# A change to a kernel

A Trainium2 kernel in raw Bass. Each change is traced through the code before it is run; then its result is given, and at the end why.

## The inputs

From the reference program:

~~~python
kernel_name = 'mk_gnn_ffn_d2_gnn_r8_f85f87'
~~~

The reference program's inputs, by name, type and shape:

~~~text
x: float32 [6250, 256]
src: int32 [200000]
dst: int32 [200000]
L0_gnn_W: float32 [256, 8, 32]
L0_gnn_att_src: float32 [8, 32]
L0_gnn_att_dst: float32 [8, 32]
L0_gnn_bias: float32 [256]
L0_ffn_gamma: float32 [256]
L0_ffn_beta: float32 [256]
L0_ffn_Wr: float32 [256, 8]
L0_ffn_br: float32 [8]
L0_ffn_W1: float32 [8, 256, 512]
L0_ffn_b1: float32 [8, 512]
L0_ffn_W2: float32 [8, 512, 256]
L0_ffn_b2: float32 [8, 256]
L1_gnn_W_f: float32 [128, 256]
L1_gnn_W_b: float32 [128, 256]
L1_gnn_bias_param: float32 [256]
L1_ffn_gate_w: float32 [256, 8]
L1_ffn_gate_b: float32 [8]
L1_ffn_w1: float32 [8, 256, 1024]
L1_ffn_b1: float32 [8, 1024]
L1_ffn_w2: float32 [8, 1024, 256]
L1_ffn_b2: float32 [8, 256]
~~~

## The kernel

This version passes the check below. Parts that the changes do not touch are left out, as marked.

~~~python
from contextlib import ExitStack
import concourse.bass as bass
from concourse import mybir
F32 = mybir.dt.float32
BF16 = mybir.dt.bfloat16
I32 = mybir.dt.int32
ALU = mybir.AluOpType
ACT = mybir.ActivationFunctionType
AX = mybir.AxisListType
P = 128
EPS = 1e-5
NEG_BIG = -1.0e38
CH = 16
ZCOLS = 1024
SUB = 2
STEPS = 8
TILES = STEPS * SUB
# ... lines 18 to 26 left out
class Shapes:
    def __init__(self, x, src, gat_W, w1, w2):
        self.N, self.D = x.shape
        self.E = src.shape[0]
        self.H = gat_W.shape[1]
        self.HD = gat_W.shape[2]
# ... lines 33 to 38 left out
        self.HW = self.HD + 1
        self.W = self.H * self.HW + 1
# ... lines 41 to 55 left out
class Core:
    def __init__(self, nc, ctx):
        self.nc, self.ctx = nc, ctx
# ... lines 59 to 68 left out
    def sb(self, ctx, name, shape, dt=F32):
        return ctx.enter_context(self.nc.sbuf_tensor(name, shape, dt))
    def ps(self, ctx, name, shape, dt=F32):
        return ctx.enter_context(self.nc.psum_tensor(name, shape, dt))
# ... lines 73 to 85 left out
class RoundTable:
    def __init__(self, nc, engine, row, depth, lag, top):
        self.nc, self.engine, self.row, self.depth, self.lag, self.top = nc, engine, row, depth, lag, top
        self.at = {}
    def fetch(self, i):
# ... lines 91 to 93 left out
        _, values = self.nc.values_load_multi_w_load_instructions(
            self.row[:, bass.ds(start + skip, n)], engines=(self.engine,), min_val=0, max_val=self.top,
            skip_runtime_bounds_check_because="the table's rows were clamped to their range when they were built")
# ... lines 97 to 126 left out
def setup(k, S, ins, C):
# ... lines 128 to 130 left out
    ch = k.sem("setup_chain")
    tr = k.sem("wfb_transposed")
    with ExitStack() as ctx:
# ... lines 134 to 139 left out
        pt = k.ps(ctx, "wfb_ps", [P, 4, P])
# ... lines 141 to 143 left out
        loads = [
            *[(C.waug[:, t, 0:S.W - 1].rearrange("p (h c) -> p h c", c=S.HW)[:, :, 0:S.HD],
# ... lines 146 to 169 left out
        def _(dve):
            c = Chain(dve, ch)
            dve.wait_ge(io, 3)
            c.mark(dve.tensor_copy(C.iota[:, :], ii[:, :]))
            c.mark(dve.tensor_scalar(C.ident[:, :], tri_i[:, :], 0.0, None, ALU.is_equal))
# ... lines 175 to 181 left out
            for a in range(2):
                for t in range(2):
                    heads = C.waug[:, t, 0:S.W - 1].rearrange("p (h c) -> p h c", c=S.HW)
                    own = heads[:, :, S.HD] if a == 0 else C.waug[:, t, S.W - 1:S.W - 1 + S.H]
                    prod = tmp[:, :].rearrange("p (h d) -> p h d", h=S.H)
                    c.link(dve.tensor_tensor(prod, heads[:, :, 0:S.HD],
                                             att[:, a, :].rearrange("p (h d) -> p h d", h=S.H), ALU.mult))
# ... lines 189 to 192 left out
        def _(pe):
            pe.wait_ge(ch, 7)
            pe.wait_ge(ld, 16 * len(loads))
            for t in range(2):
                for a in range(2):
                    last = pe.transpose(pt[:, 2 * t + a, :], wraw[:, a, t * P:(t + 1) * P], C.ident[:, :])
            last.then_inc(tr, 1)
def project_nodes(k, S, C, tag, x_res, rhs, n_out, out_sb, xn_all=None, load_x=None, affine=None, zeroed=()):
# ... lines 201 to 215 left out
    with ExitStack() as ctx:
# ... lines 217 to 224 left out
        pt = k.ps(ctx, f"{tag}_pt", [P, 2, 512])
        po = k.ps(ctx, f"{tag}_po", [P, 2, 512])
# ... lines 227 to 249 left out
        def _(dve):
            if load_x is not None:
                dve.wait_ge(xl, 1 + 16 * (S.NT // GROUP + 1))
            def group(g, first):
                for r in range(passes):
# ... lines 255 to 268 left out
                    for j in range(GROUP):
# ... lines 270 to 274 left out
                        dve.tensor_scalar(dst, src[j], mv[:, r, j, 0:1], rs[:, r, j:j + 1],
                                          ALU.subtract, ALU.mult).then_inc(ln, 1)
                        if last and affine:
                            dve.wait_ge(ln, at + (head + 3 * j + 1))
                            dve.tensor_tensor(dst, dst, affine[0][:, :], ALU.mult).then_inc(ln, 1)
# ... lines 280 to 309 left out
        def _(pe):
            def group(g, first):
                def transpose(j):
                    pe.wait_ge(ln, g * ops + (before_last + head + (j + 1) * per_row))
                    if j >= 2:
                        pe.wait_ge(tc, g * GROUP + (j - 1))
                    for c in range(2):
                        last = pe.transpose(pt[:, j % 2, c * P:(c + 1) * P], xn[:, j, c * P:(c + 1) * P],
                                            C.ident[:, :])
                    last.then_inc(tp, 1)
# ... lines 320 to 360 left out
def edge_lists(k, S, ins, T):
# ... lines 362 to 369 left out
    ch = k.sem("edge_lists_chain")
    st = k.sem("edge_lists_stored")
    with ExitStack() as ctx:
# ... lines 373 to 408 left out
        def _(sp):
# ... lines 410 to 412 left out
            def rows(dram, a):
                return dram.rearrange("(g p) c -> p g c", p=P)[:, :, a * BLK:(a + 1) * BLK]
            stores = [(4, rows(T.gat, 0), sf[:, :, :]), (5, rows(T.gat, 1), df[:, :, :]),
                      (7, T.hi[:, :], hi[:, :]), (7, T.lo[:, :], lo[:, :]),
                      (10, rows(T.gat, 2), fs[:, :, :]), (10, rows(T.gat, 3), fe[:, :, :]),
                      (10, rows(T.gnn, 0), val[:, :, :]), (10, rows(T.gnn, 1), low[:, :, :])]
            for n, out, data in stores:
                sp.wait_ge(ch, n)
# ... lines 421 to 423 left out
        def _(dve):
            c = Chain(dve, ch)
# ... lines 426 to 434 left out
            dve.wait_ge(ch, 3)
            c.mark(dve.tensor_copy(hi[:, :], flat(hi_i)))
            c.mark(dve.scalar_tensor_tensor(out=lo[:, :], in0=flat(hi_i), scalar=-float(P), in1=flat(si),
                                            op0=ALU.mult, op1=ALU.add))
            c.mark(dve.scalar_tensor_tensor(out=flat(low), in0=flat(hi_i), scalar=-float(P), in1=flat(si),
                                            op0=ALU.mult, op1=ALU.add))
            c.mark(dve.scalar_tensor_tensor(out=val[:, :, :], in0=di[:, :, own], scalar=float(S.NT), in1=hi_i[:, :, :],
                                            op0=ALU.mult, op1=ALU.add))
            dve.tensor_scalar(flat(fs), flat(fs), NEG_BIG, None, ALU.mult)
            c.mark(dve.tensor_scalar(flat(fe), flat(fe), NEG_BIG, None, ALU.mult))
def edge_tables(k, S, C, ins, T):
    nc = k.nc
    NB, NJ, NQ, SG = S.BLOCKS, S.BATCHES, S.SUPER, S.SG
    GS = P // STEPS
    ld = k.sem("block_ends_loaded")
    ch = k.sem("units_chain")
# ... lines 451 to 470 left out
    with ExitStack() as ctx:
# ... lines 472 to 510 left out
        pw = k.ps(ctx, "unit_rows_ps", [P, 4, 512])
        pg = k.ps(ctx, "vrow_ps", [P, 2, NQ])
        px = k.ps(ctx, "step_sources_ps", [P, SUB, P])
        pt = k.ps(ctx, "codes_ps", [P, 2, 4, P])
# ... lines 515 to 571 left out
        def _(dve):
            c = Chain(dve, ch)
# ... lines 574 to 577 left out
            c.link(dve.tensor_tensor(rep[:, 0, :], rep[:, 0, :], rep[:, 1, :], ALU.mult))
            c.link(dve.tensor_scalar(rep[:, 1, :], C.wiota[0:UNITS, 0:1].to_broadcast([UNITS, P]), 0.0, None,
# ... lines 580 to 601 left out
            def place(m, groups, block_of, shared):
                for j in range(groups):
                    c.link(dve.tensor_scalar(cmp[:, :], wide[:, m, 0, :], kn[:, j:j + 1], 0.0, ALU.is_le, ALU.add,
                                             accum_out=block_of[:, j:j + 1]))
                    c.link(dve.tensor_tensor_reduce(out=junk[:, :], in0=cmp[:, :], in1=wide[:, m, 1, :], scale=1.0,
                                                    scalar=0.0, op0=ALU.mult, op1=ALU.add,
# ... lines 608 to 614 left out
            c.link(dve.tensor_scalar(s0[:, :], sw[:, :], float(P), None, ALU.mult))
# ... lines 616 to 621 left out
            c.link(dve.tensor_scalar(gc[:, :], g[:, :], float(S.CODES), None, ALU.mult))
# ... lines 623 to 632 left out
            c.link(dve.tensor_scalar(node[:, :], pg[:, 0, :], float(QUAD), quad[:, 0:1], ALU.mult, ALU.add))
# ... lines 634 to 638 left out
            c.link(dve.scalar_tensor_tensor(out=C.vlocal[:, :], in0=w_f[:, :], scalar=-float(P), in1=node[:, :],
                                            op0=ALU.mult, op1=ALU.add))
        @block.tensor
        def _(pe):
# ... lines 643 to 650 left out
            for j in range(SG):
# ... lines 652 to 654 left out
                for t in range(SUB):
                    last = pe.transpose(px[:, t, :], sr[:, j, 0, t, :], C.ident[:, :])
                last.then_inc(xp, 1)
            for j in range(NJ):
# ... lines 659 to 661 left out
                for a in range(2):
                    for t in range(2):
                        last = pe.transpose(pt[:, j % 2, 2 * a + t, :], vr[:, j, a, t * P:(t + 1) * P], C.ident[:, :])
                last.then_inc(tp, 1)
            pe.wait_ge(gl, 16)
            pe.matmul(pg[:, 0, :], rep[:, 0, :], gT[:, :], start=True, stop=True)
            pe.matmul(pg[:, 1, :], rep[:, 1, :], gT[:, :], start=True, stop=True).then_inc(gv, 1)
        @block.scalar
        def _(act):
            for j in range(SG):
                act.wait_ge(xp, j + 1)
                nc.scalar.copy(sx[:, j, :, :].rearrange("p k t -> p t k"), px[:, :, :]).then_inc(xc, 1)
            for j in range(NJ):
                act.wait_ge(tp, j + 1)
                for a in range(2):
                    last = nc.scalar.copy(co[:, j, a, :].rearrange("p (u t) -> p t u", t=2),
                                          pt[:, j % 2, 2 * a:2 * a + 2, :])
                last.then_inc(tc, 1)
def gat_edges(k, S, C, T, acc):
    nc = k.nc
    H, HD, HW, W, NT = S.H, S.HD, S.HW, S.W, S.NT
    NB = S.BATCH
    RING = 4
    FEATS = W - 1
    TH = TILES * H
    PIECES = 3
    HALF = TILES // 2
    PART = TILES // 4
    CHAIN = 9
    io = k.sem("gat_iota")
    cn = k.sem("gat_constants_ready")
    wt = k.sem("gat_windows_loaded")
    li = k.sems("gat_sources_loaded", RING)
    lg = k.sems("gat_flags_loaded", RING)
    lt = k.sems("gat_targets_loaded", 2)
    ga = k.sems("gat_rows_gathered", RING)
    ot = k.sem("gat_onehot_T_ready")
    tp = k.sem("gat_onehot_turned")
    oc = k.sem("gat_onehot_copied")
    pv = k.sem("gat_dst_terms_ready")
    vr = k.sem("gat_dst_terms_read")
    us = k.sem("gat_src_terms_packed")
    xt = k.sem("gat_src_terms_turned")
    ct = k.sem("gat_tile_totals_ready")
    cm = k.sem("gat_tile_totals_moved")
    cs = k.sem("gat_tile_carries_ready")
    ce = k.sem("gat_tile_carries_moved")
    mx = k.sem("gat_maxima_ready")
    mt = k.sem("gat_maxima_turned")
    eq = k.sem("gat_exponents_ready")
    ex = k.sem("gat_numerators_ready")
    ms = k.sem("gat_messages_ready")
    rp = k.sem("gat_rescale_ready")
    rs = k.sem("gat_window_rescaled")
    sc = k.sem("gat_step_summed")
    ad = k.sem("gat_step_added")
    ch = k.sem("gat_exponent_chain")
    with ExitStack() as ctx:
        tab = k.sb(ctx, "gat_windows", [1, S.SG * P], I32)
        idx = k.sb(ctx, "gat_sources", [P, RING, TILES], I32)
        fl = k.sb(ctx, "gat_flags", [TH, RING, 2, P])
        lst = k.sb(ctx, "gat_least", [H, RING, 2, TILES])
        loc = k.sb(ctx, "gat_targets", [P, 2, TILES * P], BF16)
        g = k.sb(ctx, "gat_rows", [P, RING, TILES, W])
        oT = k.sb(ctx, "gat_onehot_T", [P, TILES, P], BF16)
        o = k.sb(ctx, "gat_onehot", [P, RING, TILES, P])
        id_b = k.sb(ctx, "gat_ident_bf", [P, P], BF16)
        sel_i = k.sb(ctx, "gat_select_int", [P, TILES], I32)
        tsel = k.sb(ctx, "gat_tile_select", [TH, TILES])
        esel = k.sb(ctx, "gat_head_select", [TH, H])
        eselT = k.sb(ctx, "gat_head_select_T", [H, TH])
        minus = k.sb(ctx, "gat_minus_one", [1, FEATS])
        run = k.sb(ctx, "gat_running", [TH, 2, P])
        rhs = k.sb(ctx, "gat_tile_totals", [TH, 2, TILES])
        cb = k.sb(ctx, "gat_tile_carries", [H, 2, 2, TILES + 1])
        pp = k.sb(ctx, "gat_previous", [H, 1])
        car = k.sb(ctx, "gat_carries", [TH, 2])
        junk = k.sb(ctx, "gat_junk", [TH, 2, TILES])
        u = k.sb(ctx, "gat_src_terms", [P, TH])
        v = k.sb(ctx, "gat_dst_terms", [P, TILES, H])
# ... lines 742 to 749 stand in the diff
        po = k.ps(ctx, "gat_sum_ps", [P, 2, 512])
        block = ctx.enter_context(nc.Block())
        A_TOT, A_CAR, A_PREV, A_RES = 0, 2 * TILES, 4 * TILES, 4 * TILES + H
        def until(eng, sem, value):
            if not isinstance(value, int) or value > 0:
                eng.wait_ge(sem, value)
        def rounds(eng, slot, tail):
            for n in range(RING):
                slot(n, 0, n)
            with eng.Fori(1, NB // RING) as i:
                for a in range(RING):
                    slot(i * RING + a, i, RING + a)
            for n in range(NB, NB + tail):
                slot(n, n // RING, n)
        def windows(engine, first, n):
            _, values = nc.values_load_multi_w_load_instructions(
                tab[0:1, bass.ds(first, n)], engines=(engine,), min_val=0, max_val=NT - 1,
                skip_runtime_bounds_check_because="the windows were clamped to their range when they were built")
            return values
        @block.sync
        def _(sp):
            sp.dma_start(tab[:, :], T.window.rearrange("(b k) -> b k", b=1)).then_inc(wt, 16)
            def slot(n, i, a):
                b = a % RING
                if a >= RING:
                    sp.wait_ge(ga[b], i * (16 * TILES))
                    sp.nop(nofuse=True)
                sp.dma_start(idx[:, b, :], T.idx[bass.ds(n, 1), :, :].rearrange("a p t -> p (a t)")).then_inc(li[b], 16)
                if a >= RING:
                    sp.wait_ge(mx, n - (RING - 1))
                    sp.nop(nofuse=True)
                rows = T.flags[bass.ds(n * TILES, TILES), :]
                sp.dma_start(fl[:, b, :, :].rearrange("p a e -> p (a e)"), rows.unsqueeze(1).to_broadcast([TILES, H, 2 * P]))\
                  .then_inc(lg[b], 16)
                sp.dma_start(lst[:, b, :, :], T.least[:, bass.ds(n * TILES, TILES)].partition_broadcast(H)).then_inc(lg[b], 16)
                if a >= 2:
                    sp.wait_ge(ot, n - 1)
                    sp.nop(nofuse=True)
                sp.dma_start(loc[:, b % 2, :], T.local[bass.ds(n * STEPS, STEPS), :].rearrange("k e -> (k e)").partition_broadcast(P))\
                  .then_inc(lt[b % 2], 16)
            rounds(sp, slot, 0)
        @block.gpsimd
        def _(pool):
            pool.iota(sel_i[:, :], pattern=[[H, TILES]], base=0, channel_multiplier=-1).then_inc(io, 1)
            def slot(n, i, a):
                b = a % RING
                pool.wait_ge(li[b], i * 16 + 16)
                pool.nop(nofuse=True)
                if a >= RING:
                    pool.wait_ge(sc, n * STEPS - STEPS * (RING - 1))
                    pool.nop(nofuse=True)
                for t in range(TILES):
                    pool.indirect_dma_start(
                        out=g[:, b, t, :], out_offset=None, in_=T.h[:, :],
                        in_offset=bass.IndirectOffsetOnAxis(ap=idx[:, b, t:t + 1], axis=0)).then_inc(ga[b], 16)
            rounds(pool, slot, 0)
        @block.scalar
        def _(act):
            def src_terms(k, i, a):
                b = a % RING
                act.wait_ge(ga[b], i * (16 * TILES) + 16 * TILES)
                nc.scalar.copy(u[:, :].rearrange("p (t h) -> p t h", h=H),
                               g[:, b, :, 0:FEATS].rearrange("p t (h c) -> p t h c", c=HW)[:, :, :, HD]).then_inc(us, 1)
# ... lines 813 to 818 stand in the diff
            def onehots(n, a):
                b = a % RING
                if a >= RING:
                    act.wait_ge(sc, n * STEPS - STEPS * (RING - 1))
                for c in range(2):
                    act.wait_ge(tp, n * 2 + (c + 1))
                    nc.scalar.copy(o[:, b, c * HALF:(c + 1) * HALF, :], pT[:, c, :, :]).then_inc(oc, 1)
            def slot(n, i, a):
                if 1 <= a <= NB:
                    src_terms(n - 1, i - (1 if a % RING == 0 else 0), a - 1)
                    numerators(n - 1, a - 1)
                if a < NB:
                    onehots(n, a)
            rounds(act, slot, 1)
        @block.vector
        def _(dve):
            dve.wait_ge(io, 1)
            dve.tensor_copy(run[:, 0, 0:TILES], sel_i[:, :]).then_inc(cn, 1)
            dve.memset(cb[:, :, :, :], NEG_BIG).then_inc(cn, 1)
            dve.memset(z[:, :], 0.0).then_inc(cn, 1)
            dve.memset(q[:, :], 0.0).then_inc(cn, 1)
            dve.memset(minus[:, :], -1.0).then_inc(cn, 1)
            dve.tensor_copy(id_b[:, :], C.ident[:, :]).then_inc(cn, 1)
            dve.memset(acc[:, :, :], 0.0).then_inc(cn, 1)
            dve.wait_ge(cn, 7)
            dve.tensor_scalar(tsel[:, :], run[:, 0, 0:TILES], 0.0, None, ALU.is_le).then_inc(cn, 1)
            dve.tensor_scalar(run[:, 1, 0:TILES], run[:, 0, 0:TILES], -float(H), None, ALU.is_gt).then_inc(cn, 1)
            dve.wait_ge(cn, 9)
            dve.tensor_tensor(tsel[:, :], tsel[:, :], run[:, 1, 0:TILES], ALU.mult).then_inc(cn, 1)
            dve.wait_ge(cn, 10)
# ... lines 849 to 862 stand in the diff
            def carries(k, a):
                b, m = a % RING, a % 2
                if not isinstance(k, int) or k > 0:
                    dve.wait_ge(cs, k)
                dve.wait_ge(cm, k + 1)
                old = cb[:, 1 - m, 0, TILES:TILES + 1]
                dve.tensor_copy(cb[:, m, 0, 0:1], old)
                dve.tensor_tensor(pp[:, :], old, fl[0:H, b, 0, 0:1], ALU.add)
                dve.tensor_tensor_scan(cb[:, m, 0, 1:TILES + 1], lst[:, b, 0, :], pH[0:H, A_TOT:A_TOT + TILES], old,
                                       ALU.add, ALU.max)
                dve.tensor_tensor_scan(cb[:, m, 1, 0:TILES][:, ::-1], lst[:, b, 1, ::-1],
                                       pH[0:H, A_TOT + TILES:A_TOT + 2 * TILES][:, ::-1], NEG_BIG,
                                       ALU.add, ALU.max).then_inc(cs, 1)
            def maxima(k, a):
                b = a % RING
                dve.wait_ge(ce, k + 1)
                for n in range(2):
                    dve.tensor_tensor_reduce(out=junk[:, n, :], in0=pH[:, A_CAR + n * TILES:A_CAR + (n + 1) * TILES],
# ... lines 881 to 887 stand in the diff
            def exponents(k, a):
                dve.wait_ge(pv, k + 1)
                dve.tensor_reduce(v[:, :, :], pV[:, :, :, :].rearrange("p t s h -> p t h s"), AX.X, ALU.add).then_inc(vr, 1)
# ... lines 891 to 897 stand in the diff
                                         op0=ALU.mult, op1=ALU.max).then_inc(ch, 1)
                dve.wait_ge(ch, k * CHAIN + 9)
                until(dve, ex, k)
                dve.tensor_tensor(q[:, 0:TH], z[:, 0:TH], z[:, TH:2 * TH], ALU.subtract)
                dve.tensor_tensor(q[0:1, TH:], z[0:1, 2 * TH:], z[0:1, TH:TH + H], ALU.subtract).then_inc(eq, 1)
            def messages(j, a, n):
                b = a % RING
                if n == 0:
# ... lines 906 to 912 stand in the diff
                dve.wait_ge(rp, j + 1)
                until(dve, ad, j * STEPS)
                rows = window(w)[:, 0:FEATS]
                dve.scalar_tensor_tensor(out=rows, in0=pH[:, A_RES:A_RES + FEATS], scalar=1.0, in1=rows,
                                         op0=ALU.add, op1=ALU.mult).then_inc(rs, 1)
            def add(j, s, w):
                dve.wait_ge(sc, j * STEPS + (s + 1))
                if s:
                    dve.wait_ge(ad, j * STEPS + s)
                else:
                    dve.wait_ge(rs, j + 1)
                dve.tensor_tensor(window(w), window(w), po[:, s % 2, 0:W], ALU.add).then_inc(ad, 1)
            def onehots(n, i, a):
                dve.wait_ge(lt[a % 2], (i * 2 + a % RING // 2) * 16 + 16)
                until(dve, tp, n * 2)
                until(dve, pv, n)
                dve.tensor_scalar(oT[:, :, :].rearrange("p t e -> p (t e)"), loc[:, a % 2, :], C.wiota[:, 0:1], None,
                                  ALU.is_equal).then_inc(ot, 1)
            def slot(n, i, a):
                chain, now, tail = 1 <= a <= NB, 2 <= a <= NB + 1, 3 <= a <= NB + 2
                h = STEPS // 2
                if now and tail:
                    w = windows(mybir.EngineType.DVE, (n - 3) * STEPS + h, STEPS)
                elif now:
                    w = [None] * h + list(windows(mybir.EngineType.DVE, (n - 2) * STEPS, h))
                elif tail:
                    w = windows(mybir.EngineType.DVE, (n - 3) * STEPS + h, h)
                if chain:
                    totals(n - 1, i - (1 if a % RING == 0 else 0), a - 1)
                if tail:
                    for s in (h, h + 1):
                        add(n - 3, s, w[s - h])
                if now:
                    messages(n - 2, a - 2, 0)
                if tail:
                    for s in (h + 2, h + 3):
                        add(n - 3, s, w[s - h])
                if chain:
                    carries(n - 1, a - 1)
                if now:
                    messages(n - 2, a - 2, 1)
                if chain:
                    maxima(n - 1, a - 1)
                if now:
                    rescale(n - 2, w[h])
                    messages(n - 2, a - 2, 2)
                    for s in (0, 1):
                        add(n - 2, s, w[h + s])
                if a < NB:
                    onehots(n, i, a)
                if chain:
                    exponents(n - 1, a - 1)
                if now:
                    messages(n - 2, a - 2, 3)
                    for s in (2, 3):
                        add(n - 2, s, w[h + s])
            rounds(dve, slot, 3)
# ... lines 970 to 976 stand in the diff
                pe.wait_ge(ex, j + 1)
                pe.wait_ge(oc, j * 2 + 1)
                until(pe, rs, j)
                out = pH[:, A_RES:A_RES + FEATS].rearrange("p (h c) -> p h c", c=HW)
                first = o[0:1, a % RING, 0, :]
                pe.matmul(out, first, f[:, a % 2, :].unsqueeze(2).to_broadcast([1, H, HW]), start=True, stop=False)
                pe.matmul(out, first, minus[:, :].rearrange("p (h c) -> p h c", c=HW), start=False, stop=True).then_inc(rp, 1)
# ... lines 984 to 990 stand in the diff
                          start=True, stop=True).then_inc(cm, 1)
            def move_carries(k, a):
                pe.wait_ge(cs, k + 1)
                until(pe, eq, k)
                for n in range(2):
                    pe.matmul(pH[:, A_CAR + n * TILES:A_CAR + (n + 1) * TILES], eselT[:, :],
                              cb[:, a % 2, n, n:n + TILES], start=True, stop=True)
# ... lines 998 to 1004 stand in the diff
                    pe.wait_ge(ms, j * 4 + (s // 2 + 1))
                if s == 0:
                    pe.wait_ge(oc, j * 2 + 2)
                until(pe, ad, j * STEPS + (s - 1))
                for t in range(SUB):
                    last = pe.matmul(po[:, s % 2, 0:W], o[:, b, s * SUB + t, :], g[:, b, s * SUB + t, :],
                                     start=t == 0, stop=t == SUB - 1)
                last.then_inc(sc, 1)
            def dst_terms(n, w):
                pe.wait_ge(ot, n + 1)
                for c in range(2):
                    until(pe, oc, n * 2 + (c - 1))
                    for t in range(HALF):
                        last = pe.transpose(pT[:, c, t, :], oT[:, c * HALF + t, :], id_b[:, :])
                    last.then_inc(tp, 1)
                until(pe, vr, n)
                for t in range(TILES):
                    last = pe.matmul(pV[:, t, :, :].rearrange("p s h -> p (s h)"), oT[:, t, :],
                                     C.adst[:, bass.ds(w[t // SUB], 1), :].rearrange("p a h -> p (a h)"),
                                     start=True, stop=True)
                last.then_inc(pv, 1)
            def slot(n, i, a):
                chain, now, tail = 1 <= a <= NB, 2 <= a <= NB + 1, 3 <= a <= NB + 2
                h = STEPS // 2
                if a < NB:
                    w = windows(mybir.EngineType.PE, n * STEPS, STEPS)
                if now:
                    factors(n - 2, a - 2)
                if chain:
                    turn_terms(n - 1)
                if tail:
                    for s in (h + 2, h + 3):
                        scatter(n - 3, a - 3, s)
                if chain:
                    move_totals(n - 1)
                if now:
                    for s in (0, 1):
                        scatter(n - 2, a - 2, s)
                if chain:
                    move_carries(n - 1, a - 1)
                    turn_maxima(n - 1)
                if now:
                    for s in (2, 3):
                        scatter(n - 2, a - 2, s)
                if a < NB:
                    dst_terms(n, w)
                if now:
                    for s in (h, h + 1):
                        scatter(n - 2, a - 2, s)
            rounds(pe, slot, 3)
def gat_finish(k, S, C, acc, x_res, x_dram):
    nc = k.nc
    NT, H, HD, HW, D = S.NT, S.H, S.HD, S.HW, S.D
    NG = NT // GROUP
    FEATS = S.W - 1
    xm = k.sem("residual_pad_clear")
    xl = k.sems("residual_x_loaded", 2)
    dn = k.sem("gat_denominators_ready")
    ch = k.sem("gat_finish_chain")
    with ExitStack() as ctx:
        den = k.sb(ctx, "gat_den", [P, NT, H])
        x = k.sb(ctx, "gat_residual", [P, 2, GROUP, D])
        y = k.sb(ctx, "gat_out", [P, GROUP, D])
        block = ctx.enter_context(nc.Block())
        last = NG - 1
        @block.gpsimd
        def _(pool):
            pool.memset(x[:, last % 2, GROUP - 1, :], 0.0).then_inc(xm, 1)
        @block.sync
        def _(sp):
            full, tail = rows_of(x_dram, S)
            sp.wait_ge(xm, 1)
            for g in range(NG):
                b = g % 2
                if g >= 2:
                    sp.wait_ge(ch, 3 * (g - 1))
                if g < last:
                    sp.dma_start(x[:, b, :, :], full[:, g * GROUP:(g + 1) * GROUP, :]).then_inc(xl[b], 16)
                else:
                    sp.dma_start(x[:, b, 0:GROUP - 1, :], full[:, g * GROUP:NT - 1, :]).then_inc(xl[b], 16)
                    sp.dma_start(x[0:S.TAIL, b, GROUP - 1, :], tail).then_inc(xl[b], 16)
        @block.vector
        def _(dve):
            heads = acc[:, :, 0:FEATS].rearrange("p n (h c) -> p n h c", c=HW)
            dve.tensor_scalar(C.out_deg[:, :], acc[:, :, FEATS], 1.0, None, ALU.add).then_inc(dn, 1)
            dve.tensor_scalar(den[:, :, :], heads[:, :, :, HD], 1e-16, None, ALU.add).then_inc(dn, 1)
# ... lines 1091 to 1093 left out
            c = Chain(dve, ch)
            for g in range(NG):
                at = slice(g * GROUP, (g + 1) * GROUP)
                shape = [P, GROUP, H, HD]
                c.link(dve.tensor_tensor(y[:, :, :].rearrange("p n (h d) -> p n h d", h=H), heads[:, at, :, 0:HD],
                                         den[:, at, :].unsqueeze(3).to_broadcast(shape), ALU.mult))
                c.link(dve.tensor_tensor(y[:, :, :], y[:, :, :], C.gat_bias[:, :].unsqueeze(1).to_broadcast([P, GROUP, D]),
# ... lines 1101 to 1113 left out
def gnn_split(k, S, C, T, z, x_res, zb3):
    nc = k.nc
    NG, W = S.NT // GROUP, S.D
    rt = k.sem("degree_roots")
    ch = k.sem("split_chain")
# ... lines 1119 to 1124 left out
    with ExitStack() as ctx:
# ... lines 1126 to 1147 left out
        def _(dve):
            c = Chain(dve, ch)
            dve.wait_ge(rt, 2)
            c.link(dve.reciprocal(C.dinv[:, :, :], sd[:, :, :]))
            def halves(out, data, swap, g):
                for a in range(2):
                    part = slice(a * P, (a + 1) * P)
                    last = dve.tensor_tensor(out[:, :, part], data[:, :, part],
                                             C.dinv[:, a ^ swap, at(g)].unsqueeze(2).to_broadcast([P, GROUP, P]), ALU.mult)
# ... lines 1157 to 1172 left out
        def _(pool):
            for g in range(NG):
                x = x_res[:, at(g), :]
                pool.tensor_tensor(x, x, C.gnn_bias[:, :].unsqueeze(1).to_broadcast([P, GROUP, W]), ALU.add).then_inc(xb, 1)
# ... lines 1177 to 1180 left out
        def _(sp):
            for g in range(NG):
                rows = slice(g * GROUP * P, (g + 1) * GROUP * P)
                sp.wait_ge(pc, 3 * g + 3)
                sp.dma_start(T.zf3[rows, :].rearrange("(i p) d -> p i d", p=P),
                             zf3[:, g % 2, :, :, :].rearrange("p i s d -> p i (s d)")).then_inc(zs[g % 2], 16)
                sp.wait_ge(xb, 2 * g + 2)
                sp.dma_start(T.x[rows, :].rearrange("(i p) d -> p i d", p=P), x_res[:, at(g), :]).then_inc(xs, 16)
# ... lines 1189 to 1191 left out
def gnn_dense(k, S, C, T, z, x_res, zb3, acc):
# ... lines 1193 to 1218 left out
    with ExitStack() as ctx:
# ... lines 1220 to 1234 left out
        pb = k.ps(ctx, "build_ps", [P, 2, 512])
        pt = k.ps(ctx, "turn_ps", [P, 2, 1024], BF16)
        py = k.ps(ctx, "back_ps", [P, 512])
        pm = k.ps(ctx, "merge_ps", [P, 512])
        pf = k.ps(ctx, "front_ps", [P, 2, 512])
        block = ctx.enter_context(nc.Block())
        def until(eng, sem, value):
            if not isinstance(value, int) or value > 0:
                eng.wait_ge(sem, value)
# ... lines 1244 to 1273 left out
        def _(dve):
            dve.wait_ge(io, 2)
            dve.tensor_copy(i2[:, :], i2_i[:, :]).then_inc(io, 1)
            dve.tensor_copy(pat[:, :, :], pat_i[:, :, :].rearrange("p h d -> p (h d)").unsqueeze(2)
                            .to_broadcast([P, CW, HITS])).then_inc(io, 1)
            dve.tensor_copy(io_b[:, :, :], C.iota[:, :].unsqueeze(2).to_broadcast([P, P, HITS])).then_inc(io, 1)
            dve.tensor_copy(id_b[:, :], C.ident[:, :]).then_inc(io, 1)
# ... lines 1281 to 1283 left out
            def onehots(q, r, k, c):
# ... lines 1285 to 1287 left out
                until(dve, bu, q * NC + (c + DUO - DUO * SLOTS))
                at = slice(2 * HITS * c, 2 * HITS * (c + DUO))
                for out, table, w, a in ((ol, io_b, P, 1), (oj, pat, CW, 0)):
                    shape = [P, QUADS, w, HITS]
                    last = dve.tensor_tensor(out[:, n, :, :, :],
                                             ct[:, k % SLOTS, a, at].rearrange("p (u t) -> p u t", t=HITS).unsqueeze(2)
                                             .to_broadcast(shape),
                                             table[:, :, :].unsqueeze(1).to_broadcast(shape), ALU.is_equal)
                last.then_inc(oh, 1)
            def add_front(q, k, c):
# ... lines 1298 to 1301 left out
                until(dve, ya, f - (CHUNKS - 1) if k >= 5 else 0)
                dve.tensor_tensor(yfT[:, at:at + CN], yfT[:, at:at + CN], pf[:, n, 0:CN], ALU.add).then_inc(ya, 1)
            def sum_back(q, k):
                n = (k - 1) % 2
                dve.wait_ge(yb, q)
                until(dve, mg, q - 2)
# ... lines 1308 to 1310 left out
            def add_back(q, k):
                w = dve.value_load(C.swin[0:1, bass.ds(q - 2, 1)], min_val=0, max_val=NT - 1)
                dve.wait_ge(mg, q - 1)
                until(dve, md, q - 2)
                rows = acc[:, bass.ds(w, 2), :].rearrange("p a f -> p (a f)")
                dve.tensor_tensor(rows, rows, pm[:, 0:2 * P], ALU.add).then_inc(md, 1)
# ... lines 1317 to 1348 left out
        def _(pe):
            pe.wait_ge(io, 8)
            def build(q, k, c):
# ... lines 1352 to 1354 left out
                until(pe, ae, q * NC + (c - 1))
# ... lines 1356 to 1360 left out
            def back_and_turn(q, k, g):
                if g == 0:
                    pe.wait_ge(ae, q * NC)
                    until(pe, yr, q - 1)
# ... lines 1365 to 1370 left out
                until(pe, te, q * GROUP + (g - 1 - GROUP))
# ... lines 1372 to 1375 left out
            def merge(q, k):
                pe.wait_ge(yr, q - 1)
                until(pe, md, q - 2)
# ... lines 1379 to 1382 left out
            def front(q, r, k, c):
# ... lines 1384 to 1388 left out
                until(pe, ya, q * HALF + ((c - 1) // 2 - 3 * HALF - 1))
# ... lines 1390 to 1406 left out
def gnn_finish(k, S, C, T, z, acc, x_res):
# ... lines 1408 to 1416 left out
    with ExitStack() as ctx:
        yfT = z[:, :, :].rearrange("p n d -> p (n d)")[:, NT * P:2 * NT * P]
        y = k.sb(ctx, "front_scaled_sb", [P, 2, PER, P])
        pt = k.ps(ctx, "front_turn_ps", [P, 2, PER, P])
        block = ctx.enter_context(nc.Block())
        @block.sync
        def _(sp):
            rows = T.x.rearrange("(i p) d -> p i d", p=P)
            for g in range(NT // GROUP):
                at = slice(g * GROUP, (g + 1) * GROUP)
                sp.dma_start(x_res[:, at, :], rows[:, at, :]).then_inc(xl[g], 16)
        @block.tensor
        def _(pe):
            for n, (a, b) in enumerate(parts):
                if n >= 2:
                    pe.wait_ge(fs, n - 1)
                for i in range(a, b):
                    last = pe.transpose(pt[:, n % 2, i - a, :], yfT[:, i * P:(i + 1) * P], C.ident[:, :])
                last.then_inc(tp, 1)
        @block.vector
        def _(dve):
            for n, (a, b) in enumerate(parts):
# ... lines 1439 to 1442 left out
                dve.tensor_tensor(y[:, n % 2, 0:b - a, :], pt[:, n % 2, 0:b - a, :],
                                  C.dinv[:, 1, a:b].unsqueeze(2).to_broadcast(shape), ALU.mult).then_inc(fs, 1)
# ... lines 1445 to 1450 left out
        def _(pool):
            c = Chain(pool, cb)
            for g in range(NT // GROUP):
                at = slice(g * GROUP, (g + 1) * GROUP)
                back = acc[:, at, :]
                c.link(pool.tensor_tensor(back, back, C.dinv[:, 0, at].unsqueeze(2).to_broadcast([P, GROUP, P]), ALU.mult))
# ... lines 1457 to 1459 left out
def route(k, S, C, tag, tok, logits, bias, choices, n_exp, capacity, idx_put, idx_get, weight, gtab):
    nc = k.nc
    NT, X = S.NT, n_exp
    groups = S.G1 if capacity is None else S.G2
    ch = k.sem(f"{tag}_route_chain")
# ... lines 1465 to 1469 left out
    with ExitStack() as ctx:
# ... lines 1471 to 1474 left out
        both = k.sb(ctx, f"{tag}_both", [P, NT, X])
# ... lines 1476 to 1481 left out
        car = k.sb(ctx, f"{tag}_car", [P, X, NT + 1])
# ... lines 1483 to 1491 left out
        pk = k.ps(ctx, f"{tag}_rank_ps", [P, 512])
        pt = k.ps(ctx, f"{tag}_total_ps", [P, 512])
        block = ctx.enter_context(nc.Block())
        grid = [P, NT, X]
        def wide(v):
            return v.unsqueeze(2).to_broadcast(grid)
        def over(v):
            return v.unsqueeze(1).to_broadcast(grid)
        @block.vector
        def _(dve):
            c = Chain(dve, ch)
# ... lines 1503 to 1506 left out
            def first_of(values, m, out):
                c.link(tt(t0[:, :, :], values[:, :, :], wide(m), ALU.is_equal))
                c.link(ts(t0[:, :, :], t0[:, :, :], -float(X), float(X), ALU.mult, ALU.add))
# ... lines 1510 to 1513 left out
            if choices == 2:
                first_of(lg, mx[:, 0, :], mk[:, 0, :, :])
                c.link(dve.tensor_copy(pv[:, :, :], lg[:, :, :]))
                c.link(ts(t0[:, :, :], mk[:, 0, :, :], 2.0 * NEG_BIG, None, ALU.mult))
# ... lines 1518 to 1525 left out
                c.link(tt(weight[:, 1, :], weight[:, 0, :], kp[:, :], ALU.mult))
                c.link(tt(both[:, :, :], mk[:, 0, :, :], mk[:, 1, :, :], ALU.add))
            else:
# ... lines 1529 to 1533 left out
                c.link(tt(pv[:, :, :], pos[:, :, :], wide(dd[:, :]), ALU.mult))
# ... lines 1535 to 1538 left out
            c.link(tt(both[:, :, :], both[:, :, :], wide(valid[:, :]), ALU.mult))
# ... lines 1540 to 1542 left out
            c.link(dve.memset(car[:, :, 0:1], 0.0))
            for e in range(X):
                c.link(dve.tensor_tensor_scan(car[:, e, 1:NT + 1], zero[:, 0:NT], tot[:, e, :], 0.0, ALU.add, ALU.add))
            c.link(tt(pos[:, :, :], pk[:, 0:NT * X].rearrange("p (n x) -> p n x", x=X),
                      car[:, :, 0:NT].rearrange("p x n -> p n x"), ALU.add))
            if capacity is None:
                c.link(ts(ng_i[:, :], car[:, :, NT], float(tok - 1), None, ALU.add))
# ... lines 1550 to 1553 left out
                c.link(ts(base[:, :], base[:, :], float(tok), None, ALU.mult))
                gg = [P, groups, X]
                c.link(tt(gc[:, :, :], gend[:, :].unsqueeze(1).to_broadcast(gg),
                          C.iota[:, 0:groups].unsqueeze(2).to_broadcast(gg), ALU.is_le))
                c.link(dve.tensor_reduce(gw[:, :], gc[:, :, :], AX.X, ALU.add))
                c.link(ts(gtab[0:1, :], gw[0:1, :], float(X - 1), None, ALU.min))
            else:
                c.link(ts(base[:, :], C.iota[:, 0:X], float(groups * tok // X), None, ALU.mult))
            for n in range(choices):
                def chosen(v, out):
                    c.link(tt(t0[:, :, :], mk[:, n, :, :], v, ALU.mult))
# ... lines 1565 to 1569 left out
                else:
                    c.link(ts(kp[:, :], sl[:, :], float(capacity) - 0.5, None, ALU.is_lt))
                    c.link(tt(weight[:, n, :], weight[:, n, :], kp[:, :], ALU.mult))
                    c.link(tt(kp[:, :], kp[:, :], valid[:, :], ALU.mult))
# ... lines 1574 to 1578 left out
                c.link(tt(sl[:, :], sl[:, :], kp[:, :], ALU.mult))
                c.link(tt(idx_put[:, n, :], sl[:, :], dd[:, :], ALU.add))
        @block.scalar
        def _(act):
            act.wait_ge(ex, 1)
            if choices == 2:
                nc.scalar.activation(kp[:, :], dd[:, :], ACT.Exp).then_inc(eo, 1)
            else:
                nc.scalar.activation(pos[:, :, :], pv[:, :, :], ACT.Exp).then_inc(eo, 1)
# ... lines 1588 to 1593 left out
class SourceCount:
    def __init__(self, k, S, C, T, tag, ctx, first, last, out):
        self.S, self.C, self.T, self.out = S, C, T, out
# ... lines 1597 to 1608 left out
        self.pd = k.ps(ctx, f"{tag}_source_counts", [P, S.NT])
# ... lines 1610 to 1613 left out
    def onehots(self, dve):
        dve.memset(self.zz[:, :], 0.0).then_inc(self.tb, 1)
        dve.tensor_copy(self.io[:, :, :], self.C.iota[:, :].unsqueeze(2).to_broadcast([P, P, 2])).then_inc(self.tb, 1)
        dve.wait_ge(self.tb, 2)
        dve.wait_ge(self.ld, 32)
        def step(i, b, t, first):
# ... lines 1620 to 1622 left out
            for out, data, w in ((self.ohl, self.lo, P), (self.ohh, self.hi, self.S.NT)):
                shape = [P, CH // 2, w, 2]
                last = dve.tensor_tensor(out[:, b, :, :, :],
                                         data[:, at].rearrange("p (u t) -> p u t", t=2).unsqueeze(2).to_broadcast(shape),
                                         self.io[:, 0:w, :].unsqueeze(1).to_broadcast(shape), ALU.is_equal)
# ... lines 1628 to 1646 left out
def put_rows(k, S, tag, xn_all, idx_put, choices, buf, zeroed, count=None):
# ... lines 1648 to 1681 left out
def experts(k, S, C, tag, tok, groups, F, func, xb, yb, w1, b1, w2, b2, expert_of):
# ... lines 1683 to 1685 left out
    D = S.D
# ... lines 1687 to 1695 left out
    with ExitStack() as ctx:
# ... lines 1697 to 1704 left out
        px = k.ps(ctx, f"{tag}_turn_ps", [P, 2, 512])
        ph = k.ps(ctx, f"{tag}_hidden_ps", [P, 2, 512])
        py = k.ps(ctx, f"{tag}_out_ps", [P, 2, 512])
# ... lines 1708 to 1729 left out
        def _(pe):
            def turn(i, b, t, first):
# ... lines 1732 to 1734 left out
                for c in range(2):
                    for q in range(Q):
                        last = pe.transpose(px[:, c, q * P:(q + 1) * P], xr[:, b, q, c * P:(c + 1) * P], C.ident[:, :])
# ... lines 1738 to 1782 left out
def take_rows(k, S, tag, idx_get, choices, weight, buf, x_res, guard, out):
    nc = k.nc
    NT, D = S.NT, S.D
    parts = NT // GROUP
    gt = k.sems(f"{tag}_rows_taken", parts)
    ch = k.sem(f"{tag}_take_chain")
    dn = k.sem(f"{tag}_x_ready")
    st = k.sem(f"{tag}_output_stored")
    with ExitStack() as ctx:
# ... lines 1792 to 1805 left out
        def _(dve):
            c = Chain(dve, ch)
# ... lines 1808 to 1812 left out
            for g in range(parts):
                at = slice(g * GROUP, (g + 1) * GROUP)
                dve.wait_ge(gt[g], 16 * GROUP * choices)
                for n in range(choices):
                    v = y[:, n, at, :]
                    c.link(dve.tensor_tensor(v, v, weight[:, n, at].unsqueeze(2).to_broadcast(shape), ALU.mult))
                    if guard:
# ... lines 1820 to 1822 left out
                        for m in range(3):
                            c.link(dve.copy_predicated(v, ok[:, m, :, :], lim[:, m, :].unsqueeze(1).to_broadcast(shape)))
# ... lines 1825 to 1852 left out
def gnn_moe_kernel(nc, ins, out):
    S = Shapes(ins["x"], ins["src"], ins["L0_gnn_W"], ins["L0_ffn_W1"], ins["L1_ffn_w1"])
    NT, D, H = S.NT, S.D, S.H
    with ExitStack() as top:
        k = Core(nc, top)
        C, T = Namespace(), Namespace()
        C.ident = k.sb(top, "ident", [P, P])
        C.ones = k.sb(top, "ones", [P, P])
        C.iota = k.sb(top, "iota", [P, P])
        C.upper = k.sb(top, "upper", [P, P])
        C.lower = k.sb(top, "lower", [P, P])
        C.wiota = k.sb(top, "wiota", [P, NT])
        C.eps = k.sb(top, "eps", [P, 1])
        C.one = k.sb(top, "one", [P, 1])
        C.waug = k.sb(top, "w_aug", [P, 2, D + 2 * H])
        C.wfb = k.sb(top, "w_fb", [P, 2, D])
        C.wr = k.sb(top, "w_router", [P, 2, S.NX1])
        C.wg = k.sb(top, "w_gate", [P, 2, S.NX2])
        C.br = k.sb(top, "b_router", [P, S.NX1])
        C.bg = k.sb(top, "b_gate", [P, S.NX2])
        C.gat_bias = k.sb(top, "gat_bias", [P, D])
        C.gnn_bias = k.sb(top, "gnn_bias", [P, D])
        C.gamma = k.sb(top, "gamma", [P, D])
        C.beta = k.sb(top, "beta", [P, D])
        C.in_deg = k.sb(top, "in_deg", [P, NT])
        C.out_deg = k.sb(top, "out_deg", [P, NT])
        C.dinv = k.sb(top, "inv_root_degrees", [P, 2, NT])
        C.vnode = k.sb(top, "vrow_nodes", [P, S.SUPER], I32)
        C.vlocal = k.sb(top, "vrow_local", [P, S.SUPER])
        C.swin = k.sb(top, "super_window", [1, S.SUPER], I32)
# ... lines 1883 to 1887 left out
        T.idx = k.dram("gat_batch_sources", [S.SG * P // STEPS, P, TILES], I32)
# ... lines 1889 to 1972 left out
~~~

## The check

Each version is built for the chip and then run in the instruction-level simulator with its race detector on. The run must end, and the outputs must be finite and agree with the reference within bounds. A version can fail by a data race, a semaphore race, a deadlock, NaN or inf, wrong values, a read of memory that it has not written, or a refusal by the build. The simulator fills memory that was never written with NaN and refuses most reads of bytes that still belong to an earlier tile.

## Change 1, to the kernel above

~~~diff
--- before.py
+++ after.py
@@ -742,8 +742,9 @@
         z = k.sb(ctx, "gat_sums", [P, 2 * TH + H])
         q = k.sb(ctx, "gat_exponents", [P, TH + H])
         f = k.sb(ctx, "gat_factors", [1, 2, H])
-        pX = k.ps(ctx, "gat_src_terms_ps", [TH, P])
-        pM = k.ps(ctx, "gat_maxima_ps", [P, TH])
+        pXM = k.ps(ctx, "gat_turned_ps", [P, 2, P])
+        pX, pM = pXM[:, 0, :], pXM[:, 1, :]
+        pW = k.ps(ctx, "gat_numerators_ps", [P, 2, TILES, H])
         pV = k.ps(ctx, "gat_dst_terms_ps", [P, TILES, PIECES, H])
         pH = k.ps(ctx, "gat_small_ps", [P, 512])
         pT = k.ps(ctx, "gat_turn_ps", [P, 2, HALF, P], BF16)
@@ -813,6 +814,7 @@
             def numerators(k, a):
                 b = a % RING
                 act.wait_ge(eq, k + 1)
+                nc.scalar.activation(pW[:, a % 2, :, :].rearrange("p t h -> p (t h)"), q[:, 0:TH], ACT.Exp)
                 nc.scalar.activation(g[:, b, :, 0:FEATS].rearrange("p t (h c) -> p t h c", c=HW)[:, :, :, HD],
                                      q[:, 0:TH].rearrange("p (t h) -> p t h", h=H), ACT.Exp)
                 nc.scalar.activation(f[:, a % 2, :], q[0:1, TH:TH + H], ACT.Exp).then_inc(ex, 1)
@@ -849,14 +851,14 @@
             dve.tensor_reduce(esel[:, :], C.ident[:, :].rearrange("p (t h) -> p h t", h=H), AX.X, ALU.add).then_inc(cn, 1)
             dve.wait_ge(wt, 16)
             dve.wait_ge(cn, 12)
-            dve.tensor_copy(eselT[:, :], pX[0:H, :]).then_inc(cn, 1)
+            dve.tensor_copy(eselT[:, :], pXM[0:H, 0, :]).then_inc(cn, 1)
             dve.wait_ge(cn, 13)
             def totals(k, i, a):
                 b = a % RING
                 dve.wait_ge(lg[b], i * 32 + 32)
                 dve.wait_ge(xt, k + 1)
-                dve.tensor_tensor_scan(run[:, 0, :], fl[:, b, 0, :], pX[:, :], NEG_BIG, ALU.add, ALU.max).then_inc(ch, 1)
-                dve.tensor_tensor_scan(run[:, 1, ::-1], fl[:, b, 1, ::-1], pX[:, ::-1], NEG_BIG, ALU.add, ALU.max).then_inc(ch, 1)
+                dve.tensor_tensor_scan(run[:, 0, :], fl[:, b, 0, :], pX, NEG_BIG, ALU.add, ALU.max).then_inc(ch, 1)
+                dve.tensor_tensor_scan(run[:, 1, ::-1], fl[:, b, 1, ::-1], pXM[:, 0, ::-1], NEG_BIG, ALU.add, ALU.max).then_inc(ch, 1)
                 dve.wait_ge(ch, k * CHAIN + 2)
                 dve.tensor_scalar(rhs[:, 0, :], tsel[:, :], run[:, 0, P - 1:P], None, ALU.mult)
                 dve.tensor_scalar(rhs[:, 1, :], tsel[:, :], run[:, 1, 0:1], None, ALU.mult).then_inc(ct, 1)
@@ -881,7 +883,7 @@
                                              in1=tsel[:, :], scale=1.0, scalar=0.0, op0=ALU.mult, op1=ALU.add,
                                              accum_out=car[:, n:n + 1]).then_inc(ch, 1)
                 dve.wait_ge(ch, k * CHAIN + 4)
-                dve.tensor_tensor_scan(run[:, 0, :], fl[:, b, 0, :], pX[:, :], car[:, 0:1], ALU.add, ALU.max).then_inc(ch, 1)
+                dve.tensor_tensor_scan(run[:, 0, :], fl[:, b, 0, :], pX, car[:, 0:1], ALU.add, ALU.max).then_inc(ch, 1)
                 dve.wait_ge(ch, k * CHAIN + 5)
                 dve.tensor_tensor_scan(run[:, 1, ::-1], fl[:, b, 1, ::-1], run[:, 0, ::-1], car[:, 1:2],
                                        ALU.add, ALU.max).then_inc(mx, 1)
@@ -891,7 +893,7 @@
                 dve.wait_ge(vr, k + 1)
                 dve.wait_ge(mt, k + 1)
                 dve.tensor_tensor(z[:, 0:TH], u[:, :], v[:, :, :].rearrange("p t h -> p (t h)"), ALU.add).then_inc(ch, 1)
-                dve.tensor_tensor(z[:, TH:2 * TH], pM[:, :], v[:, :, :].rearrange("p t h -> p (t h)"), ALU.add).then_inc(ch, 1)
+                dve.tensor_tensor(z[:, TH:2 * TH], pM, v[:, :, :].rearrange("p t h -> p (t h)"), ALU.add).then_inc(ch, 1)
                 dve.tensor_tensor(z[0:1, 2 * TH:], pH[0:1, A_PREV:A_PREV + H], v[0:1, 0, :], ALU.add).then_inc(ch, 1)
                 dve.wait_ge(ch, k * CHAIN + 8)
                 dve.scalar_tensor_tensor(out=z[:, :], in0=z[:, :], scalar=0.2, in1=z[:, :],
@@ -906,7 +908,8 @@
                     dve.wait_ge(ex, j + 1)
                 rows = g[:, b, n * PART:(n + 1) * PART, 0:FEATS].rearrange("p t (h c) -> p t h c", c=HW)
                 dve.tensor_tensor(rows[:, :, :, 0:HD], rows[:, :, :, 0:HD],
-                                  rows[:, :, :, HD:HW].to_broadcast([P, PART, H, HD]), ALU.mult).then_inc(ms, 1)
+                                  pW[:, a % 2, n * PART:(n + 1) * PART, :].unsqueeze(3).to_broadcast([P, PART, H, HD]),
+                                  ALU.mult).then_inc(ms, 1)
             def window(w):
                 return acc[:, bass.ds(w, 1), :].rearrange("p a c -> p (a c)")
             def rescale(j, w):
@@ -970,7 +973,7 @@
         @block.tensor
         def _(pe):
             pe.wait_ge(cn, 11)
-            pe.transpose(pX[0:H, :], esel[:, :], C.ident[:, :]).then_inc(cn, 1)
+            pe.transpose(pXM[0:H, 0, :], esel[:, :], C.ident[:, :]).then_inc(cn, 1)
             pe.wait_ge(cn, 13)
             pe.wait_ge(wt, 16)
             def factors(j, a):
@@ -984,7 +987,7 @@
             def turn_terms(k):
                 pe.wait_ge(us, k + 1)
                 until(pe, mx, k)
-                pe.transpose(pX[:, :], u[:, :], C.ident[:, :]).then_inc(xt, 1)
+                pe.transpose(pX, u[:, :], C.ident[:, :]).then_inc(xt, 1)
             def move_totals(k):
                 pe.wait_ge(ct, k + 1)
                 pe.matmul(pH[0:H, A_TOT:A_TOT + 2 * TILES], esel[:, :], rhs[:, :, :].rearrange("p a t -> p (a t)"),
@@ -998,7 +1001,7 @@
                 pe.transpose(pH[0:1, A_PREV:A_PREV + H], pp[:, :], C.ident[0:H, 0:H]).then_inc(ce, 1)
             def turn_maxima(k):
                 pe.wait_ge(mx, k + 1)
-                pe.transpose(pM[:, :], run[:, 1, :], C.ident[:, :]).then_inc(mt, 1)
+                pe.transpose(pM, run[:, 1, :], C.ident[:, :]).then_inc(mt, 1)
             def scatter(j, a, s):
                 b = a % RING
                 if s % 2 == 0:
~~~

### Trace

1. Hunks in order.
 - Allocation: `pX` and `pM` become two views of `pXM` ([P,2,P]), and `pW` ([P,2,TILES,H]) is new.
 - `numerators`: an extra Exp activation from `q[:, 0:TH]` into `pW[:, a % 2]`, ahead of the two existing ones.
 - DVE set-up, `totals`, `maxima` and `exponents`: the same reads, now through `pXM`, `pX` and `pM`.
 - `messages`: the multiplier comes from `pW`, not from column HD of `g`.
 - PE set-up, `turn_terms` and `turn_maxima`: the same transposes, into the views.
 - No semaphore or wait is added or removed.

2. Sizes. `esel` rearranges the 128 columns of `ident` as `(t h)` with h = H, and the full transposes of `u` and `run` need TH = 128. TILES = 16, so H = 8.
 - `pXM` holds 2·128·4 = 1024 bytes per partition, `pW` holds 2·16·8·4 = 1024, and `pV` holds 16·3·8·4 = 1536.
 - `pH` holds 2048, `pT` holds 2·8·128·2 = 4096, and `po` holds 4096.
 - Counted in whole banks: 1+1+1+1+2+2 = 8. The old set (`pX` 1, `pM` 1, `pV` 1, `pH` 1, `pT` 2, `po` 2) also came to 8. Taken as one bank per small tensor, the space fits exactly.

3. Operands.
 - The new activation reads fp32 SBUF and writes fp32 PSUM, which ScalarE may do with a 4-byte dtype.
 - `messages` has one SBUF and one PSUM tensor input and an SBUF output. The Trainium skill's PSUM page allows one PSUM tensor input to VectorE.
 - Shapes: the slice of `pW` is [P,4,8], then [P,4,8,1] broadcast to [P,4,8,HD], which matches `rows`.
 - Column HD of `g` is still written, so `scatter` still sums the denominators.
 - `pXM[:, 0, ::-1]` names the same elements as the former `pX[:, ::-1]`.

4. Do the two halves of `pXM`, now in one bank, meet across engines?
 - `turn_maxima(k)` writes `pM` after `pe.wait_ge(mx, k + 1)`. The `mx` scan follows `dve.wait_ge(ch, k * CHAIN + 5)`, and that count includes the last scan that reads `pX`. No `pX` read is left by then.
 - `turn_terms(k+1)` writes `pX` while `exponents(k)` might read `pM`. It waits `us` ≥ k+2. ACT issues `src_terms(k+1)` only after `numerators(k)`, which waits `eq` ≥ k+1. `eq` is raised after `dve.wait_ge(ch, k * CHAIN + 9)`, which covers the `pM` read.
 - With k = 0: `us` = 2 needs `eq` = 1, which needs `ch` = 9.
 - `totals(k+1)` waits `xt` ≥ k+2, and PE issues that transpose after `turn_maxima(k)`. Matmuls complete in program order.
 - At set-up the transpose raises `cn` to 12, the copy raises it to 13, and both engines wait for 13.
 The sharing of `pXM` is ordered throughout.

5. Does a transpose into one half spoil the other? A `first_mm` write clears bits over the bank, not data. Neither half accumulates, and by step 4 the other half has no pending read. Values stay intact.

6. Is `pW` written before its first read? `messages(j, a, 0)` does `dve.wait_ge(ex, j + 1)`. `ex` is raised by the third activation of `numerators(j)`, behind the `pW` one on ScalarE's strict-FIFO queue. Halves agree: block k is written with a = k and read with a = k, and inside the loop RING + a keeps the parity because RING = 4. The read follows its producer.

7. Is a half overwritten while still being read? `numerators(k+2)` reuses the half of block k and waits `eq` ≥ k+3. That `eq` comes from `exponents(k+2)`, issued a whole DVE slot after `messages(k, 3)`. By bytes, two halves suffice.

8. By bank, can ACT write one half of `pW` while DVE reads the other? Both halves lie in the same 1024 bytes, one bank, over all 128 partitions. The DVE slot ends with:
 - `exponents(n - 1, a - 1)`, whose last instruction raises `eq`;
 - then `messages(n - 2, a - 2, 3)`.
 For a = 2, `exponents(1)` raises `eq` to 2, then `messages(0, 3)` reads `pW[:, 0, 12:16, :]`. Its only wait is under `if n == 0:`, so n = 3 waits for nothing.
 ACT in slot 2 has issued `src_terms(1)` and stands at `act.wait_ge(eq, 2)` for `numerators(1)`. Once `eq` reaches 2 it writes `pW[:, 1]`.

9. Does anything hold ACT back until that read ends? `numerators` waits on `eq` alone. Earlier ACT waits (`ga` in `src_terms(1)`, `sc` and `tp` in `onehots(1)`) do not depend on `messages(0, 3)`. `ms`, raised by that message, is waited on by PE before scattering, not by ACT ahead of `numerators(1)`. Nothing makes DVE wait for `ex` = 2 before `messages(0, 3)` either; that wait comes in slot 3 with `messages(1, 0)`. The pair is unordered both ways.

10. Is the window real? The DVE multiply has 4·8·HD elements per partition with a PSUM operand, at about one per cycle, and starts just behind the instruction that releases ACT. ACT's `pW` write is its first instruction after the release. The two streams start nearly together.
 Middle trip: `messages(k, 3)` against `numerators(k+1)`, the same order each slot. Last: in slot NB, `exponents(NB-1)` precedes `messages(NB-2, 3)`, the same again. Only in slot NB+1 is there no later exponent.
 Before the change this read was of `g` in SBUF, where a different ring slot was enough. In PSUM, the Trainium skill counts a ScalarE write and a VectorE read in one bank and quadrant as a collision even at disjoint columns.

11. Remaining places: messages 0 to 2 of block k precede `exponents(k+1)` on DVE, so they are ordered before the ACT write through `eq`. No new wait exists, so no new deadlock or semaphore race arises. The numerators are the same Exp of the same inputs, so the intended values are unchanged.

12. Weighing: `pXM` is closed by the `us`/`eq`/`mx` waits. The unclosed fault is the `pW` bank, shared by ACT's `numerators(k+1)` and DVE's `messages(k, 3)`, first at k = 0. The forecast is a PSUM bank conflict reported as a data race. What remains uncertain is only how strictly disjoint columns of one bank are judged.

Verdict before the run: it fails with a data race (chance of passing: 9 in 100).

### Result

The version failed with a data race.

~~~text
PsumBankConflict: PSUM bank conflict (core 0): Activation WRITE(gat_numerators_ps) and the earlier DVE READ(gat_numerators_ps) both use PSUM bank 1, partitions 0-31, and nothing orders them: the earlier instruction is DVE instruction #414 and engine Activation is only synchronized with DVE instructions through #413.
Prior Instruction I-2516 : DVE TensorTensor out=[dt.float32@gat_rows_set+3180:[[16960, 128], [265, 4], [33, 8], [1, 32]]] in=[dt.float32@gat_rows_set+3180:[[16960, 128], [265, 4], [33, 8], [1, 32]], dt.float32@gat_numerators_ps_set+96:[[256, 128], [1, 32], [0, 32]]] op=AluOpType.mult  update:S[gat_messages_ready]++1
Current Instruction I-2256 : ACT Activation wait:S[gat_exponents_ready]>=2 out=[dt.float32@gat_numerators_ps_set+128:[[256, 128], [1, 128]]] in=[dt.float32@gat_exponents_set:[[136, 128], [1, 128]], 0, 1, 0] func=ActivationFunctionType.Exp 
~~~

## Trying a fix

Steps 8 and 9 found this fault: the DVE read at `gat_numerators_ps` +96 (instruction #414) is `messages(0, 3)`, and the Activation write at +128 behind `gat_exponents_ready` >= 2 is `numerators(1)`. ACT must therefore wait for the previous block's fourth `ms`.

~~~diff
--- before.py
+++ after.py
@@ -815,4 +815,5 @@
                 b = a % RING
                 act.wait_ge(eq, k + 1)
+                until(act, ms, k * 4)
                 nc.scalar.activation(pW[:, a % 2, :, :].rearrange("p t h -> p (t h)"), q[:, 0:TH], ACT.Exp)
                 nc.scalar.activation(g[:, b, :, 0:FEATS].rearrange("p t (h c) -> p t h c", c=HW)[:, :, :, HD],
~~~

Each block raises `ms` four times, so 4k covers `messages(k - 1, 3)` before `numerators(k)` writes `pW`. That message follows `exponents(k)` on DVE and waits for nothing, so no cycle forms. Uncounted `ms` increments come only after `ex` reaches k + 1, hence after the wait. No space is added. A second fault hidden behind the first stop remains possible, but the `pXM` ordering recounts cleanly. Chance of passing: 90 in 100.

The patched version passed the check.

The pass confirms that the `ms` wait orders the reported pair; the patched version was not run on a chip. It cures the fault and keeps both halves of `pW`, but gives up the overlap of ACT's `numerators(k)` with DVE's `messages(k - 1, 3)`. "ACT must therefore wait for the previous block's fourth `ms`" is false: issuing that message before `exponents(k)` on DVE would order the pair through `eq` instead.

## Why change 1 failed

The deciding rule, from the Trainium skill's PSUM page, is to order accesses by bank and quadrant, not by address. In `g`, separate SBUF ring slots sufficed: the two accesses touched different bytes there, and the kernel before the change passes the check. The page measures a ScalarE write against a VectorE read at disjoint columns as a collision with error 1004 and mostly wrong reads, so a run on a chip would go wrong where the two overlap in time.

The trace in hindsight. Steps 8 and 9 decided it, and the message shows their pair at k = 0. Two details are false. Step 9 lists "`sc` and `tp` in `onehots(1)`": there a = 1, and the `sc` wait stands under `if a >= RING` with RING = 4, so only `tp` applies. Step 8 says "The DVE slot ends with" exponents and message 3, but `add` for steps 2 and 3 follows. Neither alters the finding.

The result settles step 12's doubt: disjoint columns of one bank count as a conflict. Step 4's order for `pXM` holds through `us` after `eq`, and the patched version passes with no further wait there. No decisive step rested on left-out lines.

To carry over. When an operand moves from SBUF to a double-buffered PSUM tensor whose halves share a bank, check that each engine's accesses to one half are ordered, in either direction, against the other engine's accesses to the other half in the same quadrant. In particular, see whether the semaphore that releases the writer of one half is raised before the last read of the other half is issued.
